# Two conditional residual layers folded into one per-batch matrix, in a hand-synchronised five-engine pipeline

A Trainium2 kernel in raw Bass, reviewed for correctness before it was run.

## The reference

~~~python
import numpy as np
import jax
import jax.numpy as jnp
def _softmax(x, axis=-1):
    return jax.nn.softmax(x, axis=axis)
def _gelu(x):
    return jax.nn.gelu(x, approximate=True)
def _silu(x):
    return jax.nn.silu(x)
def _sigmoid(x):
    return jax.nn.sigmoid(x)
def _layernorm(x, axis=-1, eps=1e-05):
    m = jnp.mean(x, axis=axis, keepdims=True)
    v = jnp.var(x, axis=axis, keepdims=True)
    return (x - m) / jnp.sqrt(v + eps)
def _scatter_add(tgt, idx, src, axis=0):
    return tgt.at[idx].add(src)
def _segment_sum(src, seg, n):
    return jax.ops.segment_sum(src, seg, n)
kernel_name = 'mk_cond_resid_d2_seqx_r2_fed422'
def setup_inputs(seed: int=0):
    np.random.seed(seed)
    _w = jnp.asarray
    def _rec_inputs():
        import jax
        import jax.numpy as jnp
        _rk = jax.random.key(seed)
        x = -7.109e-05 + 0.9999 * jax.random.normal(jax.random.fold_in(_rk, 1), (64, 128, 2048), jnp.float32)
        _lenS = 128 - jax.random.randint(jax.random.fold_in(_rk, 7), (64,), 0, max(1, 128 // 4) + 1, jnp.int32)
        _lenS2 = 128 - jax.random.randint(jax.random.fold_in(_rk, 8), (64,), 0, max(1, 128 // 4) + 1, jnp.int32)
        itok_B_0_30 = jax.random.randint(jax.random.fold_in(_rk, 11), (64,), 0, 31, jnp.int32)
        itok_B_0_15 = jax.random.randint(jax.random.fold_in(_rk, 12), (64,), 0, 16, jnp.int32)
        return (x, itok_B_0_30, itok_B_0_15)
    x, itok_B_0_30, itok_B_0_15 = _rec_inputs()
    def _L0_cond_setup():
        import jax, jax.numpy as jnp
        import numpy as np
        B, C, D, T, S = (64, 128, 128, 2048, 32)
        key = jax.random.key(seed)
        k1, k2, k3 = jax.random.split(key, 3)
        x = jax.random.normal(k1, (B, C, T), dtype=jnp.float32)
        subjects = jax.random.randint(k2, (B,), 0, S, dtype=jnp.int64)
        weights = jax.random.normal(k3, (S, C, D), dtype=jnp.float32) * (1.0 / np.sqrt(C))
        return {'x': x, 'subjects': subjects, 'weights': weights}
    _L0_cond_all = _L0_cond_setup()
    _L0_cond_in = {k: v for k, v in _L0_cond_all.items() if k in ('weights',)}
    del _L0_cond_all
    def _L1_cond_setup():
        import jax, jax.numpy as jnp
        import numpy as np
        B, C, T = (64, 128, 2048)
        S, D = (16, 128)
        key = jax.random.key(seed)
        k1, k2, k3 = jax.random.split(key, 3)
        x = jax.random.normal(k1, (B, C, T), dtype=jnp.float32)
        condition = jax.random.randint(k2, (B,), 0, S, dtype=jnp.int64)
        bound = float(np.sqrt(6.0 / C))
        weights = jax.random.uniform(k3, (S, C, D), dtype=jnp.float32, minval=-bound, maxval=bound)
        return {'x': x, 'condition': condition, 'weights': weights}
    _L1_cond_all = _L1_cond_setup()
    _L1_cond_in = {k: v for k, v in _L1_cond_all.items() if k in ('weights',)}
    del _L1_cond_all
    return {'x': x, 'itok_B_0_30': itok_B_0_30, 'itok_B_0_15': itok_B_0_15, 'L0_cond_weights': _L0_cond_in['weights'], 'L1_cond_weights': _L1_cond_in['weights']}
def reference(x, itok_B_0_30, itok_B_0_15, L0_cond_weights, L1_cond_weights):
    import jax
    import jax.numpy as jnp
    def _L0_cond_ref(x, subjects, weights):
        import jax, jax.numpy as jnp
        import numpy as np
        B, C, D, T, S = (64, 128, 128, 2048, 32)
        w = weights[subjects]
        return jnp.einsum('bct,bcd->bdt', x, w)
    def _L1_cond_ref(x, condition, weights):
        import jax, jax.numpy as jnp
        import numpy as np
        B, C, T = (64, 128, 2048)
        S, D = (16, 128)
        W = weights[condition]
        return jnp.einsum('bct,bcd->bdt', x, W)
    x = x + _L0_cond_ref(x, itok_B_0_30, L0_cond_weights)
    x = x + _L1_cond_ref(x, itok_B_0_15, L1_cond_weights)
    return x
_drawn_inputs = setup_inputs
def setup_inputs(seed=0):
    import zlib
    import numpy as np
    out = dict(_drawn_inputs(seed))
    spreads = {}
    factors = {}
    for name, (base, spread) in spreads.items():
        noise = np.random.default_rng([zlib.crc32(name.encode()), seed]).standard_normal(out[name].shape)
        drawn = base * np.exp(spread * noise) if base else spread * noise
        out[name] = jnp.asarray(drawn.astype(out[name].dtype))
    for name, factor in factors.items():
        out[name] = (out[name] * factor).astype(out[name].dtype)
    return out
~~~

## The kernel

A first version; none has passed the check yet.

The kernel folds the two residual layers into one matrix per batch row, M = A + B + A·B, so that the output is x + Mᵀx. TensorE transposes all 32 first-layer weights once. GpSimd then picks each batch row's A, Aᵀ and B by index, TensorE forms A·B, and VectorE completes M. TensorE multiplies M with x in two halves that alternate in PSUM, and VectorE adds the product onto x in place. Eight x slots in SBUF let loads on the SP queue and stores on the ACT queue overlap the compute.

~~~python
import concourse.bass as bass
from concourse import mybir
from contextlib import ExitStack
def cond_resid_kernel(nc, x, subj, cond, w0, w1, out):
    f32 = mybir.dt.float32
    ALU = mybir.AluOpType
    ACT = mybir.ActivationFunctionType
    BATCH, C, T = x.shape
    S0, S1 = w0.shape[0], w1.shape[0]
    BANK = 512
    HALF = T // 2
    SLOTS = 8
    TURNS = BATCH // SLOTS
    PER_BANK = BANK // C
    TGROUPS = S0 // PER_BANK
    W0_PARTS = 4
    PART = S0 // W0_PARTS
    assert C == 128 and HALF == 2 * BANK and BATCH == TURNS * SLOTS and S0 == TGROUPS * PER_BANK
    assert PART % PER_BANK == 0
    w0_c = w0.rearrange("s c d -> c s d")
    w1_c = w1.rearrange("s c d -> c s d")
    ctx = ExitStack()
    with ctx:
        def sb(name, shape, dt=f32):
            return ctx.enter_context(nc.sbuf_tensor(name, shape, dt))
        def sem(name):
            return ctx.enter_context(nc.semaphore(name))
        xs = sb("xs", [C, SLOTS, T])
        w0_sb = sb("w0_sb", [C, S0, C])
        w0T_sb = sb("w0T_sb", [C, S0, C])
        w1_sb = sb("w1_sb", [C, S1, C])
        subj_sb = sb("subj_sb", [1, BATCH], subj.dtype)
        cond_sb = sb("cond_sb", [1, BATCH], cond.dtype)
        ident = sb("ident", [C, C])
        aT = sb("aT", [C, 2, C])
        bw = sb("bw", [C, 2, C])
        ab_sum = sb("ab_sum", [C, 2, C])
        m = sb("m", [C, 2, C])
        ps_x = ctx.enter_context(nc.psum_tensor("ps_x", [C, 2, HALF], f32))
        ps_ab = ctx.enter_context(nc.psum_tensor("ps_ab", [C, 2, BANK], f32))
        idx_in = sem("idx_in")
        w0_in = [sem(f"w0_in{p}") for p in range(W0_PARTS)]
        w1_in = sem("w1_in")
        x_in = [sem(f"x_in{s}") for s in range(SLOTS)]
        x_out = [sem(f"x_out{s}") for s in range(SLOTS)]
        ident_zero = sem("ident_zero")
        ident_done = sem("ident_done")
        turned = sem("turned")
        turned_out = sem("turned_out")
        picked = sem("picked")
        ab_done = sem("ab_done")
        m_done = sem("m_done")
        half_done = sem("half_done")
        half_added = sem("half_added")
        block = ctx.enter_context(nc.Block())
        @block.sync
        def _(sp):
            sp.dma_start(subj_sb[:, :], subj.rearrange("(a n) -> a n", a=1)).then_inc(idx_in, 16)
            sp.dma_start(cond_sb[:, :], cond.rearrange("(a n) -> a n", a=1)).then_inc(idx_in, 16)
            for p in range(W0_PARTS):
                sp.dma_start(w0_sb[:, p * PART:(p + 1) * PART, :],
                             w0_c[:, p * PART:(p + 1) * PART, :]).then_inc(w0_in[p], 16)
            sp.dma_start(w1_sb[:, :, :], w1_c).then_inc(w1_in, 16)
            for s in range(SLOTS):
                sp.dma_start(xs[:, s, :], x[s, :, :]).then_inc(x_in[s], 16)
            with sp.Fori(1, TURNS) as t:
                for s in range(SLOTS):
                    sp.wait_ge(x_out[s], 16 * t)
                    src = x[bass.ds(t * SLOTS + s, 1), :, :].rearrange("a c t -> c (a t)")
                    sp.dma_start(xs[:, s, :], src).then_inc(x_in[s], 16)
        @block.gpsimd
        def _(pool):
            nc.gpsimd.memset(ident[:, :], 0.0).then_inc(ident_zero, 1)
            pool.wait_ge(ident_zero, 1)
            nc.gpsimd.affine_select(out=ident[:, :], in_=ident[:, :], compare_op=ALU.not_equal, fill=1.0, base=0,
                                    pattern=[[-1, C]], channel_multiplier=1).then_inc(ident_done, 1)
            def pick(b, k):
                i = pool.value_load(subj_sb[0:1, bass.ds(b, 1)], min_val=0, max_val=S0 - 1)
                j = pool.value_load(cond_sb[0:1, bass.ds(b, 1)], min_val=0, max_val=S1 - 1)
                a = w0_sb[:, bass.ds(i, 1), :].rearrange("c a d -> c (a d)")
                at = w0T_sb[:, bass.ds(i, 1), :].rearrange("c a d -> c (a d)")
                bb = w1_sb[:, bass.ds(j, 1), :].rearrange("c a d -> c (a d)")
                nc.gpsimd.tensor_copy(aT[:, k % 2, :], at).then_inc(picked, 1)
                nc.gpsimd.tensor_copy(bw[:, k % 2, :], bb).then_inc(picked, 1)
                nc.gpsimd.tensor_tensor(ab_sum[:, k % 2, :], a, bb, ALU.add).then_inc(picked, 1)
            pool.wait_ge(idx_in, 32)
            for p in range(W0_PARTS):
                pool.wait_ge(w0_in[p], 16)
            pool.wait_ge(w1_in, 16)
            pool.wait_ge(turned_out, TGROUPS)
            for k in range(2):
                pick(k, k)
            with pool.Fori(1, BATCH // 2) as u:
                for k in range(2):
                    pool.wait_ge(m_done, u * 2 + (k - 1))
                    pick(u * 2 + k, k)
        @block.tensor
        def _(pe):
            pe.wait_ge(ident_done, 1)
            for g in range(TGROUPS):
                first = g * PER_BANK
                if first % PART == 0:
                    pe.wait_ge(w0_in[first // PART], 16)
                if g >= 4:
                    pe.wait_ge(turned_out, g - 3)
                bank = ps_x[:, g // 2 % 2, g % 2 * BANK:(g % 2 + 1) * BANK]
                for n in range(PER_BANK):
                    last = nc.tensor.transpose(bank[:, n * C:(n + 1) * C], w0_sb[:, first + n, :], ident[:, :])
                last.then_inc(turned, 1)
            def product_ab(b, k):
                pe.wait_ge(picked, b * 3 + 3)
                nc.tensor.matmul(ps_ab[:, k % 2, 0:C], aT[:, k % 2, :], bw[:, k % 2, :],
                                 start=True, stop=True).then_inc(ab_done, 1)
            def product_x(t, s, first):
                b = t * SLOTS + s
                pe.wait_ge(m_done, b + 1)
                pe.wait_ge(x_in[s], t * 16 + 16)
                for h in range(2):
                    if not (first and s == 0):
                        pe.wait_ge(half_added, b * 2 + (h - 1))
                    for n in range(2):
                        col = h * HALF + n * BANK
                        last = nc.tensor.matmul(ps_x[:, h, n * BANK:(n + 1) * BANK], m[:, s % 2, :],
                                                xs[:, s, col:col + BANK], start=True, stop=True)
                    last.then_inc(half_done, 1)
            def turn(t, first=False, final=False):
                for s in range(SLOTS):
                    if not (final and s == SLOTS - 1):
                        product_ab(t * SLOTS + (s + 1), s + 1)
                    product_x(t, s, first)
            pe.wait_ge(turned_out, TGROUPS)
            product_ab(0, 0)
            turn(0, first=True)
            with pe.Fori(1, TURNS - 1) as t:
                turn(t)
            turn(TURNS - 1, final=True)
        @block.vector
        def _(dve):
            def make_m(b, k, reused):
                dve.wait_ge(ab_done, b + 1)
                dve.wait_ge(picked, b * 3 + 3)
                if reused:
                    dve.wait_ge(half_done, b * 2 + -2)
                nc.vector.tensor_tensor(m[:, k % 2, :], ps_ab[:, k % 2, 0:C], ab_sum[:, k % 2, :],
                                        ALU.add).then_inc(m_done, 1)
            def add_x(t, s):
                b = t * SLOTS + s
                for h in range(2):
                    dve.wait_ge(half_done, b * 2 + (h + 1))
                    xh = xs[:, s, h * HALF:(h + 1) * HALF]
                    nc.vector.tensor_tensor(xh, ps_x[:, h, :], xh, ALU.add).then_inc(half_added, 1)
            def turn(t, first=False, final=False):
                for s in range(SLOTS):
                    if not (final and s == SLOTS - 1):
                        make_m(t * SLOTS + (s + 1), s + 1, reused=not (first and s == 0))
                    add_x(t, s)
            make_m(0, 0, reused=False)
            turn(0, first=True)
            with dve.Fori(1, TURNS - 1) as t:
                turn(t)
            turn(TURNS - 1, final=True)
        @block.scalar
        def _(act):
            for g in range(TGROUPS):
                act.wait_ge(turned, g + 1)
                bank = ps_x[:, g // 2 % 2, g % 2 * BANK:(g % 2 + 1) * BANK]
                dst = w0T_sb[:, g * PER_BANK:(g + 1) * PER_BANK, :].rearrange("c s d -> c (s d)")
                nc.scalar.activation(dst, bank, ACT.Copy).then_inc(turned_out, 1)
            with act.Fori(0, TURNS) as t:
                for s in range(SLOTS):
                    b = t * SLOTS + s
                    act.wait_ge(half_added, b * 2 + 2)
                    dst = out[bass.ds(b, 1), :, :].rearrange("a c t -> c (a t)")
                    act.dma_start(dst, xs[:, s, :]).then_inc(x_out[s], 16)
            for s in range(SLOTS):
                act.wait_ge(x_out[s], 16 * TURNS)
def kernel(x, itok_B_0_30, itok_B_0_15, L0_cond_weights, L1_cond_weights):
    import numpy as np
    import concourse.bacc as bacc
    from concourse.bass_utils import run_bass_kernel_spmd
    nc = bacc.Bacc("TRN2", target_bir_lowering=False, num_devices=1)
    arrays, args = {}, []
    for name, a in (("x", x), ("subj", itok_B_0_30), ("cond", itok_B_0_15),
                    ("w0", L0_cond_weights), ("w1", L1_cond_weights)):
        arrays[name] = np.ascontiguousarray(a)
        args.append(nc.dram_tensor(name, arrays[name].shape, mybir.dt.from_np(arrays[name].dtype),
                                   kind="ExternalInput").ap())
    args.append(nc.dram_tensor("out", arrays["x"].shape, mybir.dt.float32, kind="ExternalOutput").ap())
    cond_resid_kernel(nc, *args)
    return run_bass_kernel_spmd(nc, [arrays], core_ids=[0]).results[0]["out"]
~~~

## The check

The check is the build for the chip, then a run in the instruction-level simulator with its race detector on. The run must end, and the outputs must be finite and agree with the reference within bounds. The ways it can end:

A. it passes
B. a data race: two accesses to the same memory (SBUF, PSUM or DRAM) that nothing orders, a PSUM bank conflict among them
C. a semaphore race: a wait that different increments can meet, or an increment or clear that is not ordered with a wait and can change what the wait sees
D. deadlock or hang: instructions wait on each other for ever, whether the build finds the cycle, the simulator stops, or the run times out
E. NaN or inf turns up in an output or on the way
F. wrong values: finite, but they differ from the reference by more than the check allows
G. a read of memory that was never written or still holds another tile's data, or an access out of bounds
H. the build refuses the kernel: no space, an operand or instruction that the hardware rules do not allow, or a check of the builder such as low-precision accumulation
I. the chip stops the program with an error

## The review, before the run

**Algebra.** (I+Bᵀ)(I+Aᵀ) = I + Aᵀ + Bᵀ + BᵀAᵀ, so M = A + B + AB. `matmul(ps_ab, aT, bw)` gives (Aᵀ)ᵀB = AB. With `m` stationary the product is Mᵀx, and `add_x` adds x. Index and weight pairing match the reference, and everything is fp32.

**Space.** SBUF holds 64 + 16 + 16 + 8 KiB plus about 5 KiB of small tensors per partition. PSUM is four banks for `ps_x` and two for `ps_ab`.

**Transposes.** Group g uses bank g%4. `pe.wait_ge(turned_out, g - 3)` means group g-4 has been copied out. Each bank gets four 128-column transposes, so ACT's 512-column read is fully written. One increment on the last transpose suffices, since matmuls complete in program order. `w0_in[first // PART]` is awaited at g = 0, 2, 4, 6. PE waits for all eight copies before `ps_x` is used again.

**aT, bw, ab_sum (two slots).** For b = 2u+k the pool waits for `m_done >= b-1`, so M(b-2) exists. VectorE had then waited for A·B(b-2), so PE's reads of `aT` and `bw` are finished, as is its own read of `ab_sum`. Each pick makes three increments, and both readers wait for 3b+3. The total is 192.

**ps_ab.** PE writes b+1 over b-1 only after `product_x(b-1)` waited for `m_done >= b`. The two slots are separate banks.

**m.** `make_m(b)` waits for `half_done >= 2b-2`, exactly both halves of b-2. Only b = 0 and b = 1 skip the wait. SLOTS is even, so k = 8 at the turn seam lands on parity 0, matching s = 0 of the next turn.

**ps_x.** Add (b-1, h) brings `half_added` to 2b+h-1, the value PE awaits. VectorE reads one half (two banks) while PE writes the other half. The Trainium skill's page on advanced details and errata permits one instruction to read several PSUM banks.

**xs.** Half h is overwritten only after `half_done` 2b+h+1, and PE reads only that half's columns for that product. ACT stores after `half_added >= 2b+2`. SP reloads after `x_out[s] >= 16*t`. Each slot has its own load and store semaphores, with one transfer in flight on each. `idx_in` is shared by two DMAs, but the wait is for the full 32. ACT's last waits ask for 128 = 8 × 16.

**Deadlock.** PE runs ab(b+1) then x(b). VectorE runs m(b+1) then add(b). Ab(b+1) needs pick(b+1), which needs only M(b-1). X(b) needs M(b) and add(b-1), both earlier in VectorE's order. M(b+1) needs x(b-1), earlier in PE's order. No cycle exists. The peeled first turn, the loop over 1..6 and the final turn without a next M give 64 products on each side.

**Loops.** The pool peels b = 0, 1 and loops u = 1..31, reaching b = 63. SP peels turn 0 and loops 1..7. Every register index stays inside its extent: b ≤ 63, subject ≤ 30 of 32, condition ≤ 15 of 16.

**Same-engine hazards.** The identity memset and `affine_select` are separated by `ident_zero`. Pool, VectorE and ACT have no other back-to-back dependency. Pool rewrites of a slot are ordered through PE and VectorE.

**Uninitialised data.** Matmuls use `start=True`, and only columns 0:128 of each `ps_ab` bank are read. `w0T_sb` is read after all eight copies.

**Numerics.** Folding reassociates fp32 sums of 128 terms. Outputs have a spread near 2.5, so the difference should be of rounding size.

**Least trusted place.** It is `pick`: `value_load` at a register offset, then a GpSimd `tensor_tensor` whose two inputs `a` and `bb` each carry a different register offset, after a rearrange of a size-one dimension. Its synchronisation closes, so what remains is whether the builder accepts these operands. Next is the reliance on one increment after several matmuls, which the Trainium skill's TensorE page calls sound.

Chances: A 0.78, B 0.05, C 0.03, D 0.03, E 0.01, F 0.02, G 0.02, H 0.05, I 0.01.
Forecast: A

## The result

The version passed the check.

## Why

No earlier try and no run with a part left out is shown. The pass confirms the whole, and the account of which wait matters rests on reading and counting.

**The two halves of `ps_x`.** PE writes half h of row b after `pe.wait_ge(half_added, b * 2 + (h - 1))`. The add of (b-1, h) raises `half_added` to exactly 2b+h-1, so the earlier product has been read. Nothing else covers this: PE's wait for `m_done >= b+1` can be met before the add, because VectorE issues `make_m(b)` ahead of add(b-1), and its waits on `x_in` and `picked` do not depend on that add. A count one lower would let PE write banks that VectorE may still be reading. For h = 0, a count two higher would ask for add(b, 0), which needs this very product, and both engines would stop. Neither was run.

**The picked operands.** `pool.wait_ge(m_done, u * 2 + (k - 1))` means M(b-2) exists before slot b%2 is rewritten. M(b-2) was formed after `ab_done` reached b-1, so PE had finished with `aT` and `bw`. VectorE's own read of `ab_sum` was over too. One lower opens a race on all three buffers. Two higher asks for M(b), which needs pick(b) itself, and hangs. Not run.

**`m`.** The visible guard is `dve.wait_ge(half_done, b * 2 + -2)`. VectorE has already passed an equal wait: add(b-2, 1) comes before `make_m(b)` in its program and waits for `half_done >= 2(b-2)+2 = 2b-2`. By this reading that earlier wait and program order already protect the slot, and the explicit wait repeats them. PE's read of M(b) is ordered by `pe.wait_ge(m_done, b + 1)`.

**`ps_ab`.** No wait on `m_done` stands next to the matmul. A·B(b+1) follows `product_x(b-1)` on PE, which waited for `m_done >= b`, so VectorE has finished reading A·B(b-1) from that bank. The wait on `picked` beside the matmul carries the same order a second time, because pick(b+1) itself waited for `m_done >= b`. Moving `product_ab` ahead of the preceding `product_x` would remove the first protection and, by this reading, leave the second. Not run.

**`xs`.** PE alone waits on `x_in`. VectorE inherits the order through `half_done`, and ACT through `half_added`. The store waits for `b * 2 + 2`, both halves. The reload waits for `x_out[s]` at 16t, so each slot semaphore has one transfer in flight. With a threshold of `b * 2 + 1` the second half could be stored before its add.

**Setup to main loop.** The transposes borrow all four `ps_x` banks. `pe.wait_ge(turned_out, g - 3)` orders their reuse, and `pe.wait_ge(turned_out, TGROUPS)` stands before the first product. The pool waits for the same eight copies, for every `w0_in` and for `w1_in`.

**Parity and peeling.** At the turn seam k = 8 selects slot 0, which s = 0 of the next turn reads. Turn 0, turns 1..6 and the final turn give 64 products and 64 matrices. The pool's two peeled picks and u = 1..31 give 64 picks.

**Numbers.** M = A + B + AB keeps everything in fp32. The output variance is about 2 + 4 = 6, and outputs agreed within bounds.

The evidence does not give the size of the error, the allowed bounds or the run time. It also does not show which redundant-looking waits could be dropped under the race detector.

## On a chip

No chip run is shown. The increment placed only on the last of two or four TensorE instructions relies on matmuls completing in program order, which the Trainium skill's TensorE page reports from traces. The accuracy of fp32 matmuls on silicon remains open.

## The review in hindsight

The forecast of A was right. What decided it was working each reuse count in terms of b, then checking the cross-engine order: "Ab(b+1) needs pick(b+1), which needs only M(b-1)." That closed the rings, and with them the likeliest hang. The `ps_ab` argument was also sound, as it found a protecting wait in an earlier call. It did not mention that the wait on `picked` beside the matmul carries the same order through the pool.

One thing left unsaid concerns `m`. The review is right that "`make_m(b)` waits for `half_done >= 2b-2`, exactly both halves of b-2". It does not say that VectorE's earlier add(b-2, 1) already waited for the same value, so that line repeats a guard.

A smaller gap is `xs`. The review does not say that VectorE and ACT never wait on `x_in` and inherit the load order through `half_done` and `half_added`. It is true, but it should have been written down.

The place named as least trusted, the register-offset operands in `pick`, was accepted by the build.

## What to carry to other kernels

In a hand-synchronised pipeline, write each reuse wait as a count in the row number, then ask what one less would expose and what more would make it wait for itself. Look for the protecting wait in the engine's earlier instructions as well, since a buffer may be guarded by program order plus a wait made for another purpose. Reordering two calls on one engine can remove such a guard without touching any semaphore line. Check slot parity at the seam between a peeled turn and the loop.
